# A change to a kernel

A Trainium2 kernel in raw Bass. Each change is traced through the code before it is run; then its result is given, and at the end why.

## The inputs

From the reference program:

~~~python
kernel_name = 'mk_seq_preln_d2_jaxref_r8_9f8cfd'
~~~

The reference program's inputs, by name, type and shape:

~~~text
L0_attn_x: float32 [4, 512, 256]
L0_attn_q_kernel: float32 [16, 256, 128]
L0_attn_kv_kernel: float32 [2, 8, 256, 128]
L0_attn_out_kernel: float32 [16, 128, 256]
L0_attn_q_norm_scale: float32 [128]
L0_attn_k_norm_scale: float32 [128]
L0_ffn_gate_w: float32 [16, 256]
L0_ffn_w1: float32 [16, 352, 256]
L0_ffn_w2: float32 [16, 256, 176]
L0_ffn_shared_w1: float32 [704, 256]
L0_ffn_shared_w2: float32 [256, 352]
L1_attn_Wq: float32 [256, 256]
L1_attn_Wk: float32 [256, 256]
L1_attn_Wv: float32 [256, 256]
L1_attn_Wo: float32 [256, 256]
L1_attn_bo: float32 [256]
L1_ffn_w1: float32 [1024, 256]
L1_ffn_b1: float32 [1024]
L1_ffn_w2: float32 [256, 1024]
L1_ffn_b2: float32 [256]
~~~

## The kernel

This version passes the check below. Parts that the changes do not touch are left out, as marked.

~~~python
from contextlib import ExitStack
import concourse.bass as bass
from concourse import mybir
F32 = mybir.dt.float32
F32R = mybir.dt.float32r
BF16 = mybir.dt.bfloat16
ALU = mybir.AluOpType
ACT = mybir.ActivationFunctionType
AX = mybir.AxisListType
I32 = mybir.dt.int32
P = 128
BATCHES, SEQ, D = 4, 512, 256
TT = SEQ // P
KT = D // P
NTILES = BATCHES * TT
# ... lines 16 to 20 left out
STEPS = GROUPS * TT
OLDER_STEPS = STEPS - GROUPS
K_RING, V_RING, PROB_RING, PART_RING = 2 * GROUPS, 4 * GROUPS, 4, 4
# ... lines 24 to 32 left out
PAIRS = HEADS1 // 2
# ... lines 34 to 37 left out
STACK_RING = 4
COPIES = ((0, 0, 1), (0, 1, 0))
STACK_ROWS = 3 * HD1
STACKED = 2 * 2 * 16
# ... lines 42 to 47 stand in the diff
QUANT_EPS = 1e-8
def build(nc, dram, out):
    with ExitStack() as ctx:
        def sem(name):
            return ctx.enter_context(nc.semaphore(name))
        def sb(name, shape, dt=F32, where=None):
            return (where or ctx).enter_context(nc.sbuf_tensor(name, shape, dt))
        ps = ctx.enter_context(nc.psum_tensor("ps", [P, 8, 512], F32))
        copies = dram["copies"]
        x_res = sb("x_res", [P, NTILES, D])
        xn = sb("xn", [P, TT, D])
        xnT = [sb(f"xnT_{part}", [P, KT, SEQ], F32R) for part in ("hi", "lo")]
        yT = sb("yT", [P, KT, SEQ])
# ... lines 61 to 67 left out
        spare = sb("spare", [P, 2])
# ... lines 69 to 95 left out
        stage = x_res[:, TT:NTILES, :].rearrange("p (s a) d -> p s (a d)", s=STAGES)
# ... lines 97 to 116 left out
        cpieces = sb("cpieces", [3 * PIECE, SEQ], BF16, part_b)
        sg = sb("sg", [P, SG_RING, SEQ], where=part_b)
        moe_act = [sb(f"moe_act_{part}", [P, 2, SEQ], F32R, part_b) for part in ("hi", "lo")]
        part_b.close()
        part_c = ExitStack()
# ... lines 122 to 127 stand in the diff
        stack = sb("stack", [P, 4], where=part_c)
        v1 = sb("v1", [P, TT, HEADS1 * VW], where=part_c)
        qk1 = [sb(f"qk1_{part}", [P, 2, 2, SEQ], F32R, part_c) for part in ("hi", "lo")]
        qst = sb("qst", [P, STACK_RING, SEQ], F32R, part_c)
        kst = sb("kst", [P, STACK_RING, SEQ], F32R, part_c)
        qsm = sb("qsm", [P, 2, SEQ], F32R, part_c)
        nm1 = sb("nm1", [P, 2, TT, P], where=part_c)
        early = pT1[:, 1].rearrange("p h c f -> p h (c f)")
        wqk1_in, wv1_in = early[:, 0, 0:KT * 2 * D], early[:, 1, 0:KT * D]
        oT1 = sb("oT1", [P, 2, SEQ], where=part_c)
        oinv = sb("oinv", [P, 2, TT, 4], where=part_c)
        otok = sb("otok", [P, TT, D], where=part_c)
        oTn = sb("oTn", [P, KT, SEQ], where=part_c)
        wm1 = sb("wm1", [P, KT, DFF], where=part_c)
        wm2 = sb("wm2", [P, HT, D], where=part_c)
        ones = sb("ones", [P, P], where=part_c)
        wabs = sb("wabs", [P, 2], where=part_c)
        wscl = sb("wscl", [P, 2], where=part_c)
        whalf = sb("whalf", [P, 2], where=part_c)
        wmhalf = sb("wmhalf", [P, 2], where=part_c)
        b1m = sb("b1m", [P, HT], where=part_c)
        b2m = sb("b2m", [P, KT], where=part_c)
        part_c.close()
        part_d = ExitStack()
        wt1 = sb("wt1", [P, KT, DFF], F32R, part_d)
        wt2 = sb("wt2", [P, HT, D], F32R, part_d)
        wneg = sb("wneg", [P, 2, KT * DFF], where=part_d)
        hact = sb("hact", [P, H_RING, SEQ], where=part_d)
        hact2 = [sb(f"hact_{part}", [P, H_RING, SEQ], F32R, part_d) for part in ("hi", "lo")]
# ... lines 157 to 176 left out
        xn_turned, xnT_high, xnT_ready = sem("xn_turned"), sem("xnT_high"), sem("xnT_ready")
# ... lines 178 to 197 left out
        yT_ready, y_turned, y_added = sem("yT_ready"), sem("y_turned"), sem("y_added")
        c_consts_ready, zero_set = sem("c_consts_ready"), sem("zero_set")
        v_ready, v_kept = sem("v_ready"), sem("v_kept")
        qk1_ready, qk1_high, qk1_split = sem("qk1_ready"), sem("qk1_high"), sem("qk1_split")
# ... lines 202 to 207 stand in the diff
        o1_ready, oT1_kept, o1_turned = sem("o1_ready"), sem("oT1_kept"), sem("o1_turned")
        o1_inv, o1_normed = sem("o1_inv"), sem("o1_normed")
        on_turned, oTn_ready, out1_ready = sem("on_turned"), sem("oTn_ready"), sem("out1_ready")
        out1_summed = sem("out1_summed")
        quant_step, wabs_summed, quantized = sem("quant_step"), sem("wabs_summed"), sem("quantized")
        h_ready, h_act, h_high, h_split, h_used = (
            sem("h_ready"), sem("h_act"), sem("h_high"), sem("h_split"), sem("h_used"))
        block = ctx.enter_context(nc.Block())
        def wait(eng, s, value):
            if not (isinstance(value, int) and value <= 0):
                eng.wait_ge(s, value)
# ... lines 219 to 230 left out
        def s1_slot(p):
            return 1 if p % (2 * TT * PAIRS) == 2 * TT * PAIRS - 1 else p % (2 * TT * PAIRS) % S1_RING
        def s1_age(p):
            age = 1
# ... lines 235 to 240 stand in the diff
        hidden_split = lambda f: f if f < HT else None
        hidden_age = lambda f: 2 if f < 2 else 3
        @block.sync
        def _(sp):
            sp.dma_start(ident[:], dram["c_ident"]).then_inc(consts_loaded, 16)
            sp.dma_start(x_res[:, 0, :], dram["x"][0, 0:P]).then_inc(x_loaded[0], 16)
            def load_chunk(j):
                if j >= STAGES + GROUPS:
                    sp.wait_ge(wo_split, j - STAGES - GROUPS + 1)
                elif j >= STAGES:
                    sp.wait_ge(wqkv_split, j - STAGES + 1)
                src = dram["wqkv"][:, j] if j < GROUPS else dram["wo0"][:, 4 * (j - GROUPS):4 * (j - GROUPS) + 4, :]
                sp.dma_start(stage[:, j % STAGES, :], src.rearrange("p c f -> p (c f)")).then_inc(chunk_loaded[j % STAGES], 16)
            load_chunk(0)
            load_chunk(1)
            sp.dma_start(qks[:, 0:2, :], dram["qs"].unsqueeze(0).unsqueeze(0).to_broadcast((P, 2, P))
                         ).then_inc(tables_loaded, 16)
            sp.dma_start(qks[:, 2, :], dram["ks"].unsqueeze(0).to_broadcast((P, P))).then_inc(tables_loaded, 16)
            sp.dma_start(cos_in, dram["c_cos"]).then_inc(tables_loaded, 16)
            sp.dma_start(sin_in, dram["c_sin"]).then_inc(tables_loaded, 16)
            sp.dma_start(older[:], dram["c_older"]).then_inc(older_loaded, 16)
            for j in range(2, STAGES):
                load_chunk(j)
            sp.dma_start(x_res[:, 1:TT, :], dram["x"][0, P:SEQ].rearrange("(t p) d -> p t d", p=P)).then_inc(x_loaded[1], 16)
            for j in range(STAGES, CHUNKS):
                load_chunk(j)
            sp.wait_ge(wo_split, CHUNKS - GROUPS)
            sp.dma_start(x_res[:, TT:NTILES, :], dram["x"][1:BATCHES].rearrange("b (t p) d -> p (b t) d", p=P)
                         ).then_inc(x_loaded[2], 16)
            wait(sp, out0_added, BATCHES * TT)
            sp.dma_start(gate_in, dram["gate"]).then_inc(gate_loaded, 16)
            for j in range(FT):
                if j >= 2:
                    sp.wait_ge(moe_split, j - 1)
                sp.dma_start(w1_in[:, j % 2], dram["w1moe"][:, j]).then_inc(moe_loaded[j % 2], 16)
                sp.dma_start(w2_in[:, j % 2, :], dram["w2moe"][:, j]).then_inc(moe_loaded[j % 2], 16)
            wait(sp, y_added, BATCHES * TT)
            sp.dma_start(wqk1_in, dram["wqk1"]).then_inc(wqk1_loaded, 16)
            sp.dma_start(stack[:], dram["c_stack"]).then_inc(c_rest_loaded, 16)
            sp.dma_start(wv1_in, dram["wv1"]).then_inc(wv1_loaded, 16)
            for name, dst in (("wo1", wo1), ("c_vones", v1)):
                sp.dma_start(dst[:], dram[name]).then_inc(c_rest_loaded, 16)
            sp.dma_start(bo1[:], dram["bo1"].unsqueeze(0).to_broadcast((P, D))).then_inc(c_rest_loaded, 16)
            for name, dst in (("wm1", wm1), ("wm2", wm2), ("b1m", b1m), ("b2m", b2m)):
# ... lines 285 to 291 stand in the diff
            def stack_pair(b, n):
                k = b * PAIRS + n
                if n % PAIRS_T == 0:
                    sp.wait_ge(copies_kept[n // PAIRS_T], KEPT_COPIES * (b + 1))
                if k >= STACK_RING:
                    sp.wait_ge(st_ready, (k - STACK_RING + 1) * 2 * TT)
                for which, dst in enumerate((qst, kst)):
                    for h in range(2):
                        sp.dma_start(dst[64 * h:64 * h + STACK_ROWS, n % STACK_RING, :].bitcast(F32),
                                     copies[b, n // PAIRS_T, which, n % PAIRS_T * 2 + h]
                                     ).then_inc(stacked[n % STACK_RING], 16)
            for b in range(BATCHES):
                keep_copies(b, 0)
                if b == 0:
                    sp.wait_ge(c_consts_ready, 3)
                for n in range(PAIRS):
# ... lines 308 to 310 left out
            for b in range(BATCHES):
                sp.wait_ge(y_added, (BATCHES + b + 1) * TT)
                sp.dma_start(out[b].rearrange("(t p) d -> p t d", p=P),
                             x_res[:, b * TT:(b + 1) * TT, :]).then_inc(out_stored, 16)
            sp.wait_ge(out_stored, 16 * BATCHES)
        @block.gpsimd
        def _(pool):
# ... lines 318 to 329 left out
            def split_wo(j):
                pool.wait_ge(chunk_high, j + 1)
                c = 4 * (j - GROUPS)
                nc.gpsimd.tensor_tensor(wo[1][:, c:c + 4, :].rearrange("p h f -> p (h f)"), stage[:, j % STAGES, :],
                                        wo[0][:, c:c + 4, :].rearrange("p h f -> p (h f)"), ALU.subtract).then_inc(wo_split, 1)
            def part_probT(b, n, new, old):
                m = n - 7
                if (new if m >= 0 else old) and not alone(m):
                    kb, s, r = b * STEPS + m, m % 2, m % PART_RING
                    pool.wait_ge(probT_ready, kb + 1)
                    if old or m >= PART_RING:
                        pool.wait_ge(attended, kb - PART_RING + 1)
                    if not isinstance(b, int):
                        nc.gpsimd.tensor_tensor(idle[:], minus_half[:, 0:1], minus_half[:, 0:1], ALU.add)
# ... lines 344 to 347 left out
            def attention_step(b, n, old, following):
# ... lines 349 to 353 left out
                nc.gpsimd.tensor_tensor(msq[:, s, :], ssum[:, s, :], eps_sum[:], ALU.add).then_inc(meaned, 1)
# ... lines 355 to 357 left out
                nc.gpsimd.tensor_tensor(rope1[:, s, :], rope1[:, s, :], rope2[:, s, :], ALU.add).then_inc(rotated, 1)
                if (following or t < TT - 1) and g == 2:
                    tile_rms(b, t + 1)
            def tables(t):
                h2 = HD0 // 2
                three = lambda table, half: table[:, t:t + 1, half].to_broadcast((P, 3, half.stop - half.start))
# ... lines 364 to 389 left out
            def add_bias(b):
                xs = x_res[:, b * TT:(b + 1) * TT, :]
                nc.gpsimd.tensor_tensor(xs, xs, bo1[:].unsqueeze(1).to_broadcast((P, TT, D)), ALU.add
                                        ).then_inc(bias_added, 1)
            pool.wait_ge(y_added, BATCHES * TT)
            nc.gpsimd.memset(vzero[:], 0.0).then_inc(zero_set, 1)
# ... lines 396 to 400 left out
            def norm_apply(i, b):
                pool.wait_ge(xn_turned, i * KT + 1)
                pool.wait_ge(ln_rstd, i + 1)
# ... lines 404 to 416 stand in the diff
        def _(dve):
            V = nc.vector
            def x_tile(b, t):
                return x_res[:, bass.ds(b * TT + t, 1), :].rearrange("p a d -> p (a d)")
            def norm_stats(i, b, tiles=range(TT)):
                for t in tiles:
                    V.bn_stats(bn_st[:, t, :], x_tile(b, t)).then_inc(ln_stats, 1)
                if TT - 1 in tiles:
                    dve.wait_ge(ln_stats, i * TT + TT)
                    V.memset(spare[:, 0:1], 0.0)
# ... lines 427 to 429 left out
                    V.tensor_scalar(ln_ve[:], bn_mv[:, :, 1], LN_EPS, None, ALU.add).then_inc(ln_var, 1)
            def norm_apply(i, b, tiles=range(TT)):
# ... lines 432 to 434 left out
                for t in tiles:
                    V.tensor_scalar(xn[:, t, :], x_tile(b, t), bn_mv[:, t, 0:1], ln_rs[:, t:t + 1],
                                    ALU.subtract, ALU.mult).then_inc(xn_ready, 1)
            def split_xnT(i):
                for c in range(KT):
                    dve.wait_ge(xnT_high, i * KT + c + 1)
                    V.tensor_tensor(xnT[1][:, c, :], ps[:, c, :], xnT[0][:, c, :], ALU.subtract
                                    ).then_inc(xnT_ready, 1)
            V.memset(spare[:, 0:1], 0.0).then_inc(xn_turned, 1)
            def tile_stats_of(b, t):
# ... lines 445 to 447 left out
                V.memset(spare[:, 0:1], 0.0)
                V.bn_aggr(bn_mv[:, i, :], bn_st[:, i, :]).then_inc(tile_aggr, 1)
                dve.wait_ge(tile_aggr, b * TT + t + 1)
                V.tensor_scalar(ln_ve[:, i:i + 1], bn_mv[:, i, 1:2], LN_EPS, None, ALU.add).then_inc(tile_var, 1)
            def tile_apply(b, t):
                i = t % TT
                dve.wait_ge(tile_rstd, b * TT + t + 1)
                V.tensor_scalar(xn[:, i, :], x_tile(b, t), bn_mv[:, i, 0:1], ln_rs[:, i:i + 1],
                                ALU.subtract, ALU.mult).then_inc(tile_normed, 1)
            def tile_low(b, t):
                at = slice(t % TT * P, (t % TT + 1) * P)
                dve.wait_ge(tile_high, b * TT + t + 1)
                V.tensor_tensor(xnT[1][:, :, at], ps[:, 2, 0:D].rearrange("p (c f) -> p c f", c=KT), xnT[0][:, :, at],
                                ALU.subtract).then_inc(tile_ready, 1)
# ... lines 462 to 465 left out
            def split_wqkv(g):
                dve.wait_ge(chunk_high, g + 1)
                V.tensor_tensor(wqkv[1][:, g].rearrange("p c f -> p (c f)"), stage[:, g % STAGES, :],
                                wqkv[0][:, g].rearrange("p c f -> p (c f)"), ALU.subtract).then_inc(wqkv_split, 1)
# ... lines 470 to 486 left out
            def attention_step(b, n, new, old, following):
                k0, t, g = b * STEPS, n // GROUPS, n % GROUPS
                valid = lambda m: new if m >= 0 else old
# ... lines 490 to 625 left out
            def add_half(b, half):
                dve.wait_ge(y_turned, b * 2 + half + 1)
                for t in (2 * half, 2 * half + 1):
                    V.tensor_tensor(x_tile(b, t), ps[:, 7, (t % 2) * D:(t % 2 + 1) * D], x_tile(b, t),
                                    ALU.add).then_inc(y_added, 1)
            def expert_step(b, j, new, old):
# ... lines 632 to 644 left out
                if m is not None and (new if m >= 0 else old):
# ... lines 646 to 654 left out
                    V.tensor_tensor(moe_act[1][:, m % FT % 2, :], sg[:, s, :], moe_act[0][:, m % FT % 2, :],
                                    ALU.subtract).then_inc(act_ready, 1)
                elif old and j == 2:
# ... lines 658 to 666 left out
            def split_moe(j):
                dve.wait_ge(moe_high, j + 1)
                V.tensor_tensor(w1moe[1][:, j], w1_in[:, j % 2], w1moe[0][:, j], ALU.subtract)
                V.tensor_tensor(w2moe[1][:, j, :], w2_in[:, j % 2, :], w2moe[0][:, j, :], ALU.subtract
                                ).then_inc(moe_split, 1)
            dve.wait_ge(gate_high, 1)
            V.tensor_tensor(gate[1][:], gate_in, gate[0][:], ALU.subtract).then_inc(gate_split, 1)
# ... lines 674 to 683 left out
            def split_weights(count, w, w_in):
                dve.wait_ge(wc_high, count)
                V.tensor_tensor(w[1][:].rearrange("p c f -> p (c f)"), w_in, w[0][:].rearrange("p c f -> p (c f)"),
                                ALU.subtract).then_inc(wc_split, 1)
            def split_tile(b, tile, which, bank=0):
                dve.wait_ge(qk1_high, b * 4 + (2 * tile + which + 1))
                V.tensor_tensor(qk1[1][:, tile, which, :], ps[:, bank, :], qk1[0][:, tile, which, :], ALU.subtract
                                ).then_inc(qk1_split, 1)
            split_weights(1, wqk1, wqk1_in)
            def pair_step(b, n, new, old, following):
                kb, kq, i_next = b * PAIRS, b * (PAIRS // 2), b + BATCHES + 1
                valid = lambda m: new if m >= 0 else old
                for i in range(2 * TT):
                    if new:
                        p = 2 * TT * n + i
                        h, t = i // TT, i % TT
                        dve.wait_ge(s1_ready, kb * 2 * TT + p + 1)
# ... lines 701 to 707 stand in the diff
                        if old or m >= 2:
# ... lines 709 to 728 stand in the diff
                        if u == 0 and old:
                            dve.wait_ge(on_turned, KT * b)
                        dve.wait_ge(o1_turned, kq + u + 1)
                        o4 = ps[:, 7, :].rearrange("p (t h c) -> p t h c", t=TT, h=4)
                        V.reciprocal(oinv[:, u % 2, :, :], o4[:, :, :, HD1]).then_inc(o1_inv, 1)
                        dve.wait_ge(o1_inv, kq + u + 1)
# ... lines 735 to 749 stand in the diff
            dve.wait_ge(c_rest_loaded, 4 * 16)
            V.tensor_scalar(kst[:].rearrange("p r f -> p (r f)"), vzero[:], stack[:, 0:1], None, ALU.add
                            ).then_inc(c_consts_ready, 1)
            split_weights(2, wv1, wv1_in)
# ... lines 754 to 763 left out
            def ternary_weights(i):
                V.tensor_scalar(wneg[:, i, :], flat[i], wmhalf[:, i:i + 1], None, ALU.is_lt).then_inc(quant_step, 1)
                dve.wait_ge(quant_step, 7 + i)
                V.scalar_tensor_tensor(tern[i], flat[i], whalf[:, i:i + 1], wneg[:, i, :], ALU.is_gt, ALU.subtract
                                       ).then_inc(quantized, 1)
            V.memset(ones[:], 1.0).then_inc(quant_step, 1)
            for n in range(PAIRS):
                pair_step(0, n, True, False, True)
                if n >= PAIRS - 2:
                    i = n - (PAIRS - 2)
                    dve.wait_ge(wd_loaded, 4 * 16)
                    V.tensor_reduce(wabs[:, i:i + 1], flat[i], AX.X, ALU.add, apply_absolute_value=True
                                    ).then_inc(quant_step, 1)
            with dve.Fori(1, BATCHES - 1) as b:
                for n in range(PAIRS):
                    pair_step(b, n, True, True, True)
            for n in range(PAIRS):
                pair_step(BATCHES - 1, n, True, True, False)
            def mlp_step(b, f, new, old, following):
                i_next = b + 2 * BATCHES + 1
                if following and f == 2:
                    norm_stats(i_next, b + 1)
                if following and f == 4:
                    norm_apply(i_next, b + 1)
                m = hidden_split(f)
                if m is not None and (new if m >= 0 else old):
                    k, s = b * HT + m, m % HT % H_RING
                    dve.wait_ge(h_high, k + 1)
                    V.tensor_tensor(hact2[1][:, s, :], hact[:, s, :], hact2[0][:, s, :], ALU.subtract
                                    ).then_inc(h_split, 1)
                if following and f == HT:
                    split_xnT(i_next)
                if old and f in (2, 3):
                    half, i = f - 2, b + BATCHES - 1
                    dve.wait_ge(y_turned, i * 2 + half + 1)
                    for t in (2 * half, 2 * half + 1):
                        V.tensor_tensor(x_tile(b - 1, t), ps[:, 6 + half, (t % 2) * D:(t % 2 + 1) * D],
                                        x_tile(b - 1, t), ALU.add).then_inc(y_added, 1)
            for n in range(TAIL1):
                pair_step(BATCHES, n, False, True, False)
                if n == 0:
                    ternary_scales()
                    ternary_weights(0)
                if n == 1:
# ... lines 808 to 814 stand in the diff
            for f in range(HT + 1):
                mlp_step(BATCHES - 1, f, True, True, False)
            for f in range(4):
                mlp_step(BATCHES, f, False, True, False)
        @block.scalar
        def _(act):
            A = nc.scalar.activation
            def keep_xnT(i):
                for c in range(KT):
                    act.wait_ge(xn_turned, i * KT + c + 2)
                    A(xnT[0][:, c, :], ps[:, c, :], ACT.Copy).then_inc(xnT_high, 1)
            def tile_keep(b, t):
                at = slice(t % TT * P, (t % TT + 1) * P)
                act.wait_ge(tile_turned, b * TT + t + 1)
                A(xnT[0][:, :, at], ps[:, 2, 0:D].rearrange("p (c f) -> p c f", c=KT), ACT.Copy).then_inc(tile_high, 1)
            tile_keep(0, 0)
            def split_chunk(j):
# ... lines 832 to 834 left out
                A(dst, stage[:, j % STAGES, :], ACT.Copy).then_inc(chunk_high, 1)
            split_chunk(0)
            split_chunk(1)
            def attention_step(b, n, new, old, following):
                k0, t, g = b * STEPS, n // GROUPS, n % GROUPS
                valid = lambda m: new if m >= 0 else old
                m = n - 7
                if valid(m):
# ... lines 843 to 848 left out
                    A(probT[:, s], ps[:, 5, 0:2 * P].rearrange("p (h f) -> p h f", h=2), ACT.Copy).then_inc(probT_ready, 1)
                m = n - 9
                if valid(m):
# ... lines 852 to 855 left out
                    A(enc[0][:, s, :], ps[:, 6, 0:2 * P], ACT.Copy).then_inc(enc_high, 1)
                if new:
# ... lines 858 to 861 left out
                    A(sq[:, s, :], ps[:, s, 0:3 * P], ACT.Square).then_inc(squared, 1)
                    if old:
                        act.wait_ge(attended, k - V_RING + GROUPS + 1)
                    A(v0[:, n % V_RING, :], ps[:, s, 3 * P:4 * P], ACT.Copy).then_inc(v0_kept, 1)
                m = n - 2
                if valid(m):
                    k = k0 + m
                    act.wait_ge(qk_turned, k + 1)
                    A(qkT[:, m % K_RING, :, :], ps[:, 2, 0:3 * P].rearrange("p (h f) -> p h f", h=3), ACT.Copy
                      ).then_inc(qkT_ready, 1)
                if new and (following or t < TT - 1) and g == 5:
# ... lines 873 to 900 left out
            def split_moe(j):
                act.wait_ge(moe_loaded[j % 2], 32 * (j // 2 + 1))
                A(w1moe[0][:, j], w1_in[:, j % 2], ACT.Copy)
                A(w2moe[0][:, j, :], w2_in[:, j % 2, :], ACT.Copy).then_inc(moe_high, 1)
            def expert_step(b, j, new, old):
                if new and isinstance(b, int) and j + 2 < FT:
# ... lines 907 to 910 left out
                if m is not None and (new if m >= 0 else old):
# ... lines 912 to 916 left out
                    A(moe_act[0][:, m % FT % 2, :], sg[:, sg_slot(m), :], ACT.Copy).then_inc(act_high, 1)
                if new and j == FT:
                    keep_xnT(b + 1)
                if new and j == 0:
                    act.wait_ge(route_step, b * ROUTE + 4 + 2)
                    A(gexp, lg[:], ACT.Exp).then_inc(gate_exp, 1)
                if new and j < FT and j not in (2, 3):
                    silu(b, j, old)
                if old and j == 1:
                    act.wait_ge(y_used, b * FT)
                    for c in range(KT):
                        A(yT[:, c, :], ps[:, 4 + c, :], ACT.Copy).then_inc(yT_ready, 1)
            def silu(b, j, old):
# ... lines 930 to 933 left out
                A(sg[:, sg_slot(j), :], ps[:, j % 2, :], ACT.Silu).then_inc(silu_ready, 1)
            act.wait_ge(gate_loaded, 16)
            A(gate[0][:], gate_in, ACT.Copy).then_inc(gate_high, 1)
# ... lines 937 to 945 left out
            def split_weights(loaded, w, w_in):
                act.wait_ge(loaded, 16)
                A(w[0][:].rearrange("p c f -> p (c f)"), w_in, ACT.Copy).then_inc(wc_high, 1)
            def split_tile(b, tile, which, bank=0, old=True):
                if old and which == 0:
                    act.wait_ge(copies_kept[tile], KEPT_COPIES * b)
                act.wait_ge(qk1_ready, b * 4 + (2 * tile + which + 1))
                A(qk1[0][:, tile, which, :], ps[:, bank, :], ACT.Copy).then_inc(qk1_high, 1)
            def keep_values(b, half, old):
                if old and half == 0:
                    act.wait_ge(o1_ready, b * (PAIRS // 2))
                act.wait_ge(v_ready, 2 * b + half + 1)
# ... lines 958 to 963 stand in the diff
                for i in range(2 * TT):
                    m = n - 1 if i >= TT else n - 2
                    if valid(m):
                        e = (i - TT) % (2 * TT)
                        h, c, u = e // TT, e % TT, m // 2
                        if e == 0 and m % 2 == 0 and (old or m >= 4):
                            act.wait_ge(o1_ready, kq + u - 1)
# ... lines 971 to 990 stand in the diff
                        if old or u >= 2:
                            act.wait_ge(o1_turned, kq + u - 1)
                        A(oT1[:, u % 2, :], ps[:, 6, :], ACT.Copy).then_inc(oT1_kept, 1)
            split_tile(0, 0, 0, 0, False)
            split_tile(0, 0, 1, 1, False)
            split_weights(wv1_loaded, wv1, wv1_in)
            act.wait_ge(c_rest_loaded, 4 * 16)
            for n in range(PAIRS):
                pair_step(0, n, True, False, True)
            with act.Fori(1, BATCHES - 1) as b:
                for n in range(PAIRS):
                    pair_step(b, n, True, True, True)
            for n in range(PAIRS):
                pair_step(BATCHES - 1, n, True, True, False)
            act.wait_ge(wd_loaded, 4 * 16)
            def mlp_step(b, f, new, old, following):
                if new and f < HT:
# ... lines 1008 to 1011 left out
                    A(hact[:, s, :], ps[:, 2 + f % 2, :], ACT.Gelu, bias=b1m[:, f:f + 1]).then_inc(h_act, 1)
# ... lines 1013 to 1015 left out
                    A(hact2[0][:, s, :], hact[:, s, :], ACT.Copy).then_inc(h_high, 1)
                if following and f == HT:
                    keep_xnT(b + 2 * BATCHES + 1)
                if old and f == 0:
                    act.wait_ge(h_used, b * HT)
                    for c in range(KT):
                        A(yT[:, c, :], ps[:, 4 + c, :], ACT.Identity, bias=b2m[:, c:c + 1]).then_inc(yT_ready, 1)
# ... lines 1023 to 1033 left out
        def _(pe):
# ... lines 1035 to 1054 left out
            def attention_step(b, n, new, old, following):
                k0 = b * STEPS
                valid = lambda m: new if m >= 0 else old
# ... lines 1058 to 1159 left out
            def expert_step(b, j, new, old):
# ... lines 1161 to 1181 left out
                if new and j == 0:
                    pe.wait_ge(xnT_ready, b * KT + KT)
# ... lines 1184 to 1189 left out
                if new and j < FT:
# ... lines 1191 to 1194 left out
                    for half in range(2):
                        for c in range(KT):
                            ins = split_product(ps[:, 2 * half + j % 2, :], [w[:, j, c, half, :] for w in w1moe],
                                                [x[:, c, :] for x in xnT], c == 0, c == KT - 1)
# ... lines 1199 to 1229 left out
            def project_tile(b, tile, which, bank=0):
                at = which * D + tile * P
                for c in range(KT):
                    ins = split_product(ps[:, bank, :], [w[:, c, at:at + P] for w in wqk1],
                                        [x[:, c, :] for x in xnT], c == 0, c == KT - 1)
                ins.then_inc(qk1_ready, 1)
            def project_values(b, half):
                for t in (2 * half, 2 * half + 1):
                    for c in range(KT):
                        ins = split_product(ps[:, 0, t % 2 * D:(t % 2 + 1) * D], [x[:, c, t * P:(t + 1) * P] for x in xnT],
# ... lines 1240 to 1247 left out
            def turn_out(b, c):
                for t in range(TT):
                    ins = T(ps[:, 0, t * P:(t + 1) * P], otok[:, t, c * P:(c + 1) * P], ident[:])
                ins.then_inc(on_turned, 1)
            def project_out(b, half):
                for t in (2 * half, 2 * half + 1):
                    for c in range(KT):
                        ins = MM(ps[:, 0, (t % 2) * D:(t % 2 + 1) * D],
# ... lines 1256 to 1262 stand in the diff
                        k, p = kb + n, 2 * TT * n + i
                        h, t = i // TT, i % TT
                        rows = slice(64 * h, 64 * h + 64)
                        if i == 0:
                            pe.wait_ge(stacked[n % STACK_RING], STACKED * (b * 2 + n // STACK_RING + 1))
                        if old or p >= s1_age(p):
                            pe.wait_ge(s1_max, kb * 2 * TT + p - s1_age(p) + 1)
                        MM(ps[:, 1 + s1_slot(p), :], qst[rows, n % STACK_RING, t * P:(t + 1) * P],
                           kst[rows, n % STACK_RING, :], start=True, stop=True).then_inc(s1_ready, 1)
                    m = n - 1 if i >= TT else n - 2
                    if valid(m):
                        e = (i - TT) % (2 * TT)
                        k = kb + m
                        h, c = e // TT, e % TT
                        rows = slice(64 * h, 64 * h + 64)
                        if e == 0:
                            pe.wait_ge(qsm_ready, k + 1)
                        if old or m >= 1 or e >= 2:
# ... lines 1281 to 1287 stand in the diff
                        if old or m >= 1:
                            pe.wait_ge(qsm_ready, k)
                        if n % 2 == 1 and valid((n - 5) // 2):
                            pe.wait_ge(o1_normed, kq + (n - 5) // 2 + 1)
# ... lines 1292 to 1295 left out
                    if valid(u) and i in ((5, 7) if n % 2 else (1, 3)):
                        c = (i - 5) // 2 if n % 2 else 2 + i // 2
                        if c == 0:
                            if old or u >= 1:
                                pe.wait_ge(oT1_kept, kq + u)
                            if u == 0:
                                pe.wait_ge(v_kept, 2 * b + 2)
                        pe.wait_ge(p1_ready, (kb + 2 * u + 1) * 2 * TT + TT + c + 1)
                        for h in range(4):
                            col = (4 * (u % (PAIRS // 2)) + h) * VW
# ... lines 1306 to 1310 left out
                    if n % 2 == 0 and valid((n - 4) // 2) and i == 6:
                        u = (n - 4) // 2
                        pe.wait_ge(oT1_kept, kq + u + 1)
                        if valid(n - 1):
                            pe.wait_ge(qsm_ready, kb + n)
                        else:
                            pe.wait_ge(o1_normed, kq + u)
# ... lines 1318 to 1373 stand in the diff
                project_tile(0, 0, which, which)
            for n in range(PAIRS):
                pair_step(0, n, True, False, True)
            with pe.Fori(1, BATCHES - 1) as b:
                for n in range(PAIRS):
                    pair_step(b, n, True, True, True)
            for n in range(PAIRS):
                pair_step(BATCHES - 1, n, True, True, False)
            def mlp_step(b, f, new, old, following):
                def down(m):
# ... lines 1384 to 1388 left out
                            ins = MM(ps[:, 4 + c, :], wt2[:, m % HT, c * P:(c + 1) * P],
                                     hact2[part][:, m % HT % H_RING, :], start=m % HT == 0 and part == 1,
                                     stop=m % HT == HT - 1 and part == 0)
# ... lines 1392 to 1404 stand in the diff
                        for part in (1, 0):
                            ins = MM(ps[:, 2 + f % 2, :], wt1[:, c, f * P:(f + 1) * P], xnT[part][:, c, :],
                                     start=c == 0 and part == 1, stop=c == KT - 1 and part == 0)
# ... lines 1408 to 1410 left out
                if old and f in (2, 3):
                    half, i = f - 2, b + BATCHES - 1
                    pe.wait_ge(yT_ready, i * KT + KT)
                    for t in (2 * half, 2 * half + 1):
                        for c in range(KT):
                            ins = T(ps[:, 6 + half, (t % 2) * D + c * P:(t % 2) * D + (c + 1) * P],
                                    yT[:, c, t * P:(t + 1) * P], ident[:])
                    ins.then_inc(y_turned, 1)
            for n in range(TAIL1):
# ... lines 1420 to 1426 stand in the diff
                        pe.wait_ge(quantized, 2)
                    mlp_step(0, f, True, False, True)
            with pe.Fori(1, BATCHES - 1) as b:
# ... lines 1430 to 1435 left out
def kernel(**inputs):
# ... lines 1437 to 1454 left out
    for half in range(2):
        up[half, 0:EXPERTS * INTER] = w1[:, half * INTER:(half + 1) * INTER, :].reshape(-1, D)
        up[half, EXPERTS * INTER:FEATS] = s1[half * SHARED:(half + 1) * SHARED]
# ... lines 1458 to 1472 left out
    angle = np.arange(SEQ, dtype=np.float32)[:, None] / np.float32(10000.0) ** frac
# ... lines 1474 to 1502 left out
~~~

## The check

Each version is built for the chip and then run in the instruction-level simulator with its race detector on. The run must end, and the outputs must be finite and agree with the reference within bounds. A version can fail by a data race, a semaphore race, a deadlock, NaN or inf, wrong values, a read of memory that it has not written, or a refusal by the build. The simulator fills memory that was never written with NaN and refuses most reads of bytes that still belong to an earlier tile.

## Change 1, to the kernel above

~~~diff
--- before.py
+++ after.py
@@ -42,6 +42,7 @@
 KEPT_COPIES = 2 * 3 * 16
 S1_RING = 3
 SCALE1 = 0.25
+RAW_USES, FIRST_USES, LAST_USES = 8, 6, 6
 DFF = 1024
 HT = DFF // P
 H_RING = 3
@@ -122,6 +123,7 @@
         wqk1 = [sb(f"wqk1_{part}", [P, KT, 2 * D], F32R, part_c) for part in ("hi", "lo")]
         wv1 = [sb(f"wv1_{part}", [P, KT, D], F32R, part_c) for part in ("hi", "lo")]
         vzero = sb("vzero", [P, STACK_RING * SEQ], where=part_c)
+        raw = vzero[:].rearrange("p (r f) -> p r f", r=STACK_RING)[:, 0:2, :]
         pT1 = sb("pT1", [P, 2, 4, TT, SEQ], where=part_c)
         wo1 = sb("wo1", [P, KT, D], where=part_c)
         bo1 = sb("bo1", [P, D], where=part_c)
@@ -202,6 +204,7 @@
         stacked = [sem(f"stacked{i}") for i in range(STACK_RING)]
         copies_kept = [sem(f"copies_kept{tile}") for tile in range(2)]
         bias_added = sem("bias_added")
+        raw_kept, raw_used = sem("raw_kept"), sem("raw_used")
         s1_ready, s1_max = sem("s1_ready"), sem("s1_max")
         m_turned, qsm_ready = sem("m_turned"), sem("qsm_ready")
         st_ready, p1_ready = sem("st_ready"), sem("p1_ready")
@@ -235,6 +238,10 @@
             while s1_slot(p - age) != s1_slot(p):
                 age += 1
             return age
+        def raw_before(b):
+            if isinstance(b, int) and b in (0, BATCHES):
+                return 0 if b == 0 else FIRST_USES + RAW_USES * (BATCHES - 2) + LAST_USES
+            return b * RAW_USES - (RAW_USES - FIRST_USES)
         MLP_AFTER = {2: (0,), 3: (1, 2, 3, 4, 5, 6, 7, 8)}
         TAIL1 = 4
         hidden_used = lambda f: -1 if f == 0 else f - 2 if f >= 2 else None
@@ -285,7 +292,10 @@
                 sp.dma_start(dst[:], dram[name]).then_inc(wd_loaded, 16)
             def keep_copies(b, tile):
                 for which in range(2):
-                    sp.wait_ge(qk1_split, b * 4 + 2 * tile + which + 1)
+                    if b == 0 and tile == 0:
+                        sp.wait_ge(qk1_split, which + 1)
+                    else:
+                        sp.wait_ge(raw_used, (raw_before(b) if tile else raw_before(b - 1) + 4) + which + 1)
                     for copy, part in enumerate(COPIES[which]):
                         sp.dma_start(copies[b, tile, which, :, copy * HD1:(copy + 1) * HD1, :],
                                      qk1[part][:, tile, which, :].bitcast(F32)).then_inc(copies_kept[tile], 16)
@@ -404,13 +414,37 @@
                 for t in range(TT):
                     nc.gpsimd.tensor_scalar(xn[:, t, :], x_res[:, b * TT + t, :], bn_mv[:, t, 0:1], ln_rs[:, t:t + 1],
                                             ALU.subtract, ALU.mult).then_inc(xn_ready, 1)
+            def low_part(b, off, parts, high, highs):
+                pool.wait_ge(raw_kept, raw_before(b) + off + 1)
+                pool.wait_ge(high, highs)
+                nc.gpsimd.tensor_tensor(parts[1], raw[:, off % 2, :], parts[0], ALU.subtract).then_inc(raw_used, 1)
+            def low_tile(b, off, batch, tile, which):
+                low_part(b, off, [x[:, tile, which, :] for x in qk1], qk1_high, batch * 4 + 2 * tile + which + 1)
+            def add_out(b, off, half):
+                pool.wait_ge(raw_kept, raw_before(b) + off + 1)
+                xs = x_res[:, (b - 1) * TT + 2 * half:(b - 1) * TT + 2 * half + 2, :].rearrange("p t d -> p (t d)")
+                nc.gpsimd.tensor_tensor(xs, raw[:, off % 2, :], xs, ALU.add).then_inc(raw_used, 1)
             for b in range(BATCHES):
                 i = b + BATCHES + 1
+                for which in range(2):
+                    low_tile(b, which, b, 1, which)
                 rstd(i)
                 norm_apply(i, (b + 1) % BATCHES)
                 if b + 1 < BATCHES:
                     pool.wait_ge(xn_ready, i * TT + TT)
                     add_bias(b + 1)
+                for c in range(KT):
+                    low_part(b, 2 + c, [x[:, c, :] for x in xnT], xnT_high, i * KT + c + 1)
+                if b + 1 < BATCHES:
+                    for which in range(2):
+                        low_tile(b, 4 + which, b + 1, 0, which)
+                if b >= 1:
+                    if b == 1:
+                        pool.wait_ge(bias_added, BATCHES - 1)
+                    for half in range(2):
+                        add_out(b, (6 if b + 1 < BATCHES else 4) + half, half)
+            for half in range(2):
+                add_out(BATCHES, half, half)
             with pool.Fori(2 * BATCHES + 1, 3 * BATCHES) as i:
                 rstd(i)
         @block.vector
@@ -701,7 +735,7 @@
                         col = 64 * h + MAX_ROW
                         V.tensor_reduce(nm1[:, n % 2, t, col:col + 1], ps[:, 1 + s1_slot(p), :], AX.X, ALU.max,
                                         negate=True).then_inc(s1_max, 1)
-                    if i == 2 and valid(n - 1):
+                    if i == 1 and valid(n - 1):
                         m = n - 1
                         k = kb + m
                         dve.wait_ge(m_turned, k + 1)
@@ -709,20 +743,13 @@
                             dve.wait_ge(st_ready, (k - 1) * 2 * TT)
                         V.tensor_tensor(qsm[:, m % 2, :], ps[:, 7, :], qst[:, m % STACK_RING, :], ALU.add
                                         ).then_inc(qsm_ready, 1)
-                    if new and (n, i) in ((0, 6), (1, 4)):
-                        split_tile(b, 1, n)
-                    if following and (n, i) in ((6, 0), (6, 4)):
-                        split_tile(b + 1, 0, i // 4)
                     if new and n == 1 and i % 2 == 1:
                         if i == 1:
+                            if not following:
+                                dve.wait_ge(raw_used, raw_before(2))
                             dve.wait_ge(xn_ready, i_next * TT)
                             V.memset(spare[:, 1:2], 0.0)
                         norm_stats(i_next, (b + 1) % BATCHES, (i // 2,))
-                    if new and n == 5 and i in (0, 4):
-                        c = i // 4
-                        dve.wait_ge(xnT_high, i_next * KT + c + 1)
-                        V.tensor_tensor(xnT[1][:, c, :], ps[:, 0, :], xnT[0][:, c, :], ALU.subtract
-                                        ).then_inc(xnT_ready, 1)
                     if i == 2 * TT - 1 and n % 2 == 0 and valid((n - 4) // 2):
                         u = (n - 4) // 2
                         c0 = (u % (PAIRS // 2)) * 4 * HD1
@@ -735,15 +762,6 @@
                         V.tensor_tensor(otok[:, :, c0:c0 + 4 * HD1].rearrange("p t (h c) -> p t h c", h=4),
                                         o4[:, :, :, 0:HD1], oinv[:, u % 2, :, :].unsqueeze(3).to_broadcast((P, TT, 4, HD1)),
                                         ALU.mult).then_inc(o1_normed, 1)
-                    if old and (n, i) in (((7, 0), (7, 4)) if new else ((3, 5), (3, 7))):
-                        half = i // 4 if new else i // 7
-                        xs = x_res[:, bass.ds((b - 1) * TT + 2 * half, 2), :]
-                        dve.wait_ge(out1_ready, 2 * b - 1 + half)
-                        if half == 0:
-                            dve.wait_ge(bias_added, b)
-                            V.memset(spare[:, 1:2], 0.0)
-                        V.tensor_tensor(xs, ps[:, 0, :].rearrange("p (t d) -> p t d", t=2), xs, ALU.add
-                                        ).then_inc(out1_summed, 1)
             split_tile(0, 0, 0, 0)
             split_tile(0, 0, 1, 1)
             dve.wait_ge(zero_set, 1)
@@ -808,7 +826,7 @@
                     ternary_weights(1)
                 for f in MLP_AFTER.get(n, ()):
                     mlp_step(0, f, True, False, True)
-            dve.wait_ge(out1_summed, 2 * BATCHES)
+            dve.wait_ge(raw_used, raw_before(BATCHES) + 2)
             with dve.Fori(1, BATCHES - 1) as b:
                 for f in range(HT + 1):
                     mlp_step(b, f, True, True, True)
@@ -958,6 +976,9 @@
                 A(v1[:, 2 * half:2 * half + 2, :].rearrange("p t (h c) -> p t h c", h=HEADS1)[:, :, :, 0:HD1],
                   ps[:, 0, :].rearrange("p (t h c) -> p t h c", t=2, h=HEADS1), ACT.Copy).then_inc(v_kept, 1)
             split_weights(wqk1_loaded, wqk1, wqk1_in)
+            def keep_raw(b, off):
+                wait(act, raw_used, raw_before(b) + off - 1)
+                A(raw[:, off % 2, :], ps[:, 0, :], ACT.Copy).then_inc(raw_kept, 1)
             def pair_step(b, n, new, old, following):
                 kb, kq = b * PAIRS, b * (PAIRS // 2)
                 valid = lambda m: new if m >= 0 else old
@@ -971,20 +992,27 @@
                         act.wait_ge(st_ready, (kb + m) * 2 * TT + e + 1)
                         A(pT1[:, u % 2, 2 * (m % 2) + h, c, :], ps[:, 4 + e % 2, :], ACT.Exp, scale=SCALE1
                           ).then_inc(p1_ready, 1)
-                    if new and (n, i) in ((0, 4), (1, 2)):
+                    if new and (n, i) in ((0, 5), (1, 3)):
                         split_tile(b, 1, n, 0, old)
-                    if following and (n, i) in ((5, 6), (6, 2)):
-                        split_tile(b + 1, 0, n - 5)
-                    if new and (n, i) in ((2, 6), (3, 2)):
+                        keep_raw(b, n)
+                    if new and (n, i) in ((2, 5), (3, 0)):
                         keep_values(b, n - 2, old)
-                    if new and (n, i) in ((4, 6), (5, 2)):
-                        j, c = b + BATCHES + 1, n - 4
+                    if old and (n, i) in (((3, 2), (3, 4)) if new else ((3, 0), (3, 2))):
+                        c = i // 2 - 1 if new else i // 2
+                        act.wait_ge(on_turned, KT * b - 1 + c)
+                        A(oTn[:, c, :], ps[:, 0, :], ACT.Copy).then_inc(oTn_ready, 1)
+                    if new and (n, i) in ((3, 6), (4, 0)):
+                        j, c = b + BATCHES + 1, n - 3
                         act.wait_ge(xn_turned, j * KT + c + 2)
                         A(xnT[0][:, c, :], ps[:, 0, :], ACT.Copy).then_inc(xnT_high, 1)
-                    if old and (n, i) in (((3, 6), (4, 2)) if new else ((3, 0), (3, 2))):
-                        c = n - 3 if new else i // 2
-                        act.wait_ge(on_turned, KT * b - 1 + c)
-                        A(oTn[:, c, :], ps[:, 0, :], ACT.Copy).then_inc(oTn_ready, 1)
+                        keep_raw(b, 2 + c)
+                    if following and (n, i) in ((4, 5), (5, 3)):
+                        split_tile(b + 1, 0, n - 4)
+                        keep_raw(b, n)
+                    if old and (n, i) in (((6, 5), (7, 3)) if new else ((3, 4), (3, 6))):
+                        half = n - 6 if new else i // 2 - 2
+                        act.wait_ge(out1_ready, 2 * b - 1 + half)
+                        keep_raw(b, half if not new else 6 + half if following else 4 + half)
                     if n % 2 == 0 and i == 5 and valid((n - 4) // 2):
                         u = (n - 4) // 2
                         act.wait_ge(o1_ready, kq + u + 1)
@@ -1256,7 +1284,7 @@
                                  oTn[:, c, t * P:(t + 1) * P], wo1[:, c, :], start=c == 0, stop=c == KT - 1)
                 ins.then_inc(out1_ready, 1)
             def pair_step(b, n, new, old, following):
-                kb, kq, i_next = b * PAIRS, b * (PAIRS // 2), b + BATCHES + 1
+                kb, kq, i_next, before = b * PAIRS, b * (PAIRS // 2), b + BATCHES + 1, raw_before(b)
                 valid = lambda m: new if m >= 0 else old
                 for i in range(2 * TT):
                     if new:
@@ -1281,7 +1309,7 @@
                             pe.wait_ge(p1_ready, k * 2 * TT + e - 1)
                         MM(ps[:, 4 + e % 2, :], kst[rows, m % STACK_RING, c * P:(c + 1) * P], qsm[rows, m % 2, :],
                            start=True, stop=True).then_inc(st_ready, 1)
-                    if i == 2 and valid(n - 1):
+                    if i == 1 and valid(n - 1):
                         m = n - 1
                         k = kb + m
                         pe.wait_ge(s1_max, (k + 1) * 2 * TT)
@@ -1318,56 +1346,54 @@
                         for t in range(TT):
                             ins = T(ps[:, 7, t * P:(t + 1) * P], oT1[:, u % 2, t * P:(t + 1) * P], ident[:])
                         ins.then_inc(o1_turned, 1)
-                    if new and (n, i) == (0, 3):
-                        if not old:
+                    if new and (n, i) == (0, 5):
+                        if old:
+                            pe.wait_ge(raw_kept, before)
+                        else:
                             pe.wait_ge(qk1_split, 2)
                         project_tile(b, 1, 0)
-                    if new and (n, i) == (1, 1):
-                        pe.wait_ge(qk1_split, b * 4 + 3)
+                    if new and (n, i) == (1, 3):
+                        pe.wait_ge(raw_kept, before + 1)
                         project_tile(b, 1, 1)
                     if new and (n, i) == (2, 5):
                         if not old:
                             pe.wait_ge(wc_split, 2)
-                        pe.wait_ge(qk1_split, b * 4 + 4)
+                        pe.wait_ge(raw_kept, before + 2)
                         project_values(b, 0)
-                    if new and (n, i) == (3, 1):
+                    if new and (n, i) == (3, 0):
                         pe.wait_ge(v_kept, 2 * b + 1)
                         project_values(b, 1)
-                    if old and (n, i) == ((3, 5) if new else (3, 0)):
+                    if old and (n, i) == ((3, 2) if new else (3, 0)):
                         if new:
                             pe.wait_ge(v_kept, 2 * b + 2)
                         pe.wait_ge(o1_normed, kq)
                         turn_out(b - 1, 0)
-                    if old and (n, i) == ((4, 1) if new else (3, 2)):
+                    if old and (n, i) == ((3, 4) if new else (3, 2)):
                         pe.wait_ge(oTn_ready, KT * b - 1)
                         turn_out(b - 1, 1)
-                    if new and (n, i) == (4, 5):
+                    if new and (n, i) == (3, 6):
                         if old:
                             pe.wait_ge(oTn_ready, KT * b)
                         else:
                             pe.wait_ge(v_kept, 2)
                         turn_chunk(i_next, 0)
-                    if new and (n, i) == (5, 1):
-                        pe.wait_ge(xnT_ready, i_next * KT + 1)
+                    if new and (n, i) == (4, 0):
+                        pe.wait_ge(raw_kept, before + 3)
                         turn_chunk(i_next, 1)
-                    if following and (n, i) == (5, 5):
-                        pe.wait_ge(xnT_ready, i_next * KT + KT)
+                    if following and (n, i) == (4, 5):
+                        pe.wait_ge(raw_used, before + 4)
                         project_tile(b + 1, 0, 0)
-                    if following and (n, i) == (6, 1):
-                        pe.wait_ge(qk1_split, b * 4 + 5)
+                    if following and (n, i) == (5, 3):
+                        pe.wait_ge(raw_kept, before + 5)
                         project_tile(b + 1, 0, 1)
                     if old and (n, i) == ((6, 5) if new else (3, 4)):
-                        if following:
-                            pe.wait_ge(qk1_split, b * 4 + 6)
-                        elif new:
-                            pe.wait_ge(xnT_ready, i_next * KT + KT)
+                        if new:
+                            pe.wait_ge(raw_kept, before + (6 if following else 4))
                         pe.wait_ge(oTn_ready, KT * b)
                         project_out(b - 1, 0)
-                    if old and (n, i) == ((7, 1) if new else (3, 6)):
-                        pe.wait_ge(out1_summed, 2 * b - 1)
+                    if old and (n, i) == ((7, 3) if new else (3, 6)):
+                        pe.wait_ge(raw_kept, before + (1 if not new else 7 if following else 5))
                         project_out(b - 1, 1)
-                if old and new and n == PAIRS - 1:
-                    pe.wait_ge(out1_summed, 2 * b)
             pe.wait_ge(xnT_ready, BATCHES * KT + KT)
             pe.wait_ge(wc_split, 1)
             for which in range(2):
@@ -1392,13 +1418,17 @@
                     ins.then_inc(h_used, 1)
                 m = hidden_used(f)
                 if following and f == HT:
+                    if not old:
+                        pe.wait_ge(raw_kept, raw_before(BATCHES) + 2)
                     turn_xn(b + 2 * BATCHES + 1)
                 if f in (0, HT) and (new if m >= 0 else old):
                     down(m)
                 if new and f < HT:
                     k = b * HT + f
-                    if f == 0:
-                        pe.wait_ge(xnT_ready, (b + 2 * BATCHES) * KT + KT)
+                    if f == 0 and not old:
+                        pe.wait_ge(raw_used, raw_before(BATCHES - 1) + 4)
+                    elif f == 0:
+                        pe.wait_ge(xnT_ready, (b + BATCHES) * KT + KT)
                     if old or f >= 2:
                         pe.wait_ge(h_act, k - 1)
                     for c in range(KT):
@@ -1420,7 +1450,7 @@
                 pair_step(BATCHES, n, False, True, False)
                 if n == 0:
                     pe.wait_ge(quant_step, 3)
-                    pe.wait_ge(xnT_ready, 2 * BATCHES * KT + KT)
+                    pe.wait_ge(raw_used, raw_before(BATCHES - 1) + 4)
                     MM(ps[:, 1, 0:2], ones[:], wabs[:], start=True, stop=True).then_inc(wabs_summed, 1)
                 for f in MLP_AFTER.get(n, ()):
                     if f == 0:
~~~

### Trace

1. Hunks in order.
   - Constants: `RAW_USES, FIRST_USES, LAST_USES = 8, 6, 6`.
   - `raw`: a view of slots 0 and 1 of `vzero`.
   - Semaphores `raw_kept`, `raw_used`; count helper `raw_before`.
   - SP `keep_copies`: waits move from `qk1_split` to `raw_used`, except for the first tile.
   - Pool: `low_part`, `low_tile`, `add_out` read `raw` and write `qk1[1]`, `xnT[1]`, `x_res`.
   - DVE: qsm step moves to i == 1. Its bank 0 splits and residual adds go. A `raw_used` wait is added at n == 1 and one before the MLP loop.
   - ACT: `keep_raw` copies bank 0 into `raw`; the bank 0 schedule is reordered.
   - PE: bank 0 waits move to `raw_kept`/`raw_used`; the max turn moves to i == 1; MLP waits are changed.

2. Counts. `raw_before` gives 0 for b=0, 6 for b=1, 14 for b=2, 22 for b=3, and 6+16+6 = 28 for b=4. ACT's middle-batch offsets run (0,5) 0, (1,3) 1, (3,6) 2, (4,0) 3, (4,5) 4, (5,3) 5, (6,5) 6, (7,3) 7. Pool consumes offsets 0 to 7 in the same order. Batch 0 uses 0 to 5, batch 3 uses 0 to 3 and then 4 and 5, and the tail uses 0 and 1. All totals agree. `keep_raw` waits for `raw_before(b) + off - 1`, the release of the same slot two uses earlier, so the two-slot ring closes.

3. Legality. Pool's operands are `raw`, `qk1`, `xnT` and `x_res`, all in SBUF. The Trainium skill's PSUM page bars GpSimd from PSUM; ACT makes that move instead. `xs` is 2 x 256 = 512 wide, the same as a `raw` slot.

4. First write of `raw`, against the zero fill and its readers. Pool's memset signals `zero_set`, and DVE reads `vzero` into `kst` with `c_consts_ready`. SP waits `c_consts_ready, 3` before stacking pairs, PE waits `stacked` at i == 0, and `project_tile(b, 1, 0)` follows at (0,5). ACT waits `qk1_ready` from that project before its first copy. The printed `vzero` reader is ordered.

5. Does bank 0 stay safe? In batch 1, PE at (0,5) waits `raw_kept` 6, at (1,3) 7, at (2,5) 8; `v_kept` and `oTn_ready` carry it to (3,6). At (4,0) it waits 9 and at (4,5) `raw_used` 10, meaning both low halves of `xnT` are written. Then 11, 12 and 13 follow. Each new PE write comes after ACT has copied the previous contents. Closed.

6. Could the max turn at i == 1 deadlock? PE waits `s1_max, (k + 1) * 2 * TT`, all of pair n-1, which DVE produced before its step n. DVE then waits `m_turned`. For odd n the bank 7 wait is for `o1_normed`, given at i == 7 of the previous even step. No cycle is seen.

7. Residual adds and norms. In batch 3, DVE waits `raw_used` 14 before `norm_stats` of batch 0. Count 14 ends the b=1 group whose last two uses are `add_out` on batch 0. For the MLP, `xnT_ready` no longer gets four middle indices of KT = 2, so `(b + BATCHES) * KT + KT` gives 12 at b=1: 10 from before plus 2 from `split_xnT(9)`. Closed.

8. Who else owns the bytes of `raw`? Byte offsets per partition from the start of part_c: `wqk1` is two of 2 x 512 x 4 = 4096, so 0 to 8192. `wv1` is two of 2048, so 8192 to 12288. `vzero` is 4 x 512 x 4 = 8192, so 12288 to 20480. `raw`, slots 0 and 1, is 12288 to 16384. `part_c.close()` comes before part_d, whose first tensors are `wt1` (2 x 1024 x 4 = 8192, 0 to 8192) and `wt2` (8 x 256 x 4 = 8192, 8192 to 16384). With freed space reused from the same base, `raw` lies exactly over the upper half of `wt2`, m = 4 to 7. Before the change `vzero` was dead long before `wt2` was written; now it lives through the tail.

9. When is `wt2` written? DVE runs `ternary_weights(1)` in tail step n == 1, and its `scalar_tensor_tensor(tern[i], ...)` produces the second ternary weight. The definition of `tern` is left out, but `wt2` is the second ternary weight that PE reads in `down`, and PE gates the MLP on `quantized, 2`.

10. Is that write ordered after Pool's reads of `raw` in batch 3? Offsets 4 and 5 are copied by ACT at (6,5) and (7,3), and Pool's `add_out` releases them as `raw_used` 27 and 28. In the tail, PE waits `raw_used, raw_before(BATCHES - 1) + 4` = 26 before the `wabs` product. DVE reaches `ternary_weights(1)` through `wabs_summed`, `quant_step` and the attention semaphores from PE. Its own wait, `raw_before(BATCHES) + 2` = 30, comes only after the whole tail. ACT's waits for 27 and 28 are in tail step 3. Pool's next signals towards DVE, from `rstd`, serve norms used in the MLP steps after n == 3. So nothing printed orders DVE's write of `wt2` after Pool's reads for counts 27 and 28.

11. Can the opposite order hold? Pool's `add_out` waits only for `raw_kept`, so it does not wait for `quantized` either. The pair, a Pool read of bytes 12288 to 16384 and a DVE write of 8192 to 16384, is unordered both ways. Pool usually runs early, but no semaphore says so.

12. What follows in the tail? At (3,4) and (3,6) ACT's `keep_raw(BATCHES, 0)` and `(BATCHES, 1)` write the same 4 KiB. PE passed `quantized, 2` at f == 0 after n == 2, so these ACT writes come after the ternary weights and overwrite them. `down(4)` to `down(7)` would then read projection data under the name `wt2`: an earlier tile's bytes, or wrong values if read. This fault is certain, but later in the run.

13. Weighing. The counts, ring and bank 0 handoffs hold. The failure is the lifetime of `raw` under `wt2`. It is met first as DVE's unordered write in tail step 1 against Pool's last batch 3 reads, which a race detector should report as a data race. If that pair went unreported, the next outcome would be the stale read of `wt2` by PE. The forecast is a data race.

Verdict before the run: it fails with a data race (chance of passing: 5 in 100).

### Result

The version failed with a data race.

~~~text
RaceCondition: Single-core race (core 0)
WRITE(wt2) without proper synchronization with prior op READ(vzero) which is Pool instruction #722, but this WRITE is only synchronized with Pool instructions through #721.
Prior Instruction I-1677 :  PL TensorTensor wait:S[raw_kept]>=27 out=[dt.float32@x_res_set+2048:[[4096, 128], [1, 512]]] in=[dt.float32@vzero_set:[[2048, 128], [1, 512]], dt.float32@x_res_set+2048:[[4096, 128], [1, 512]]] op=AluOpType.add  update:S[raw_used]++1
Current Instruction I-5881 : DVE TensorScalarPtr wait:S[quant_step]>=8 out=[dt.float32r@wt2_set:[[2048, 128], [1, 2048]]] in=[dt.float32@wm2_set:[[2048, 128], [1, 2048]], dt.float32@whalf_set+1:[[2, 128], [1, 1]], dt.float32@wneg_set+2048:[[4096, 128], [1, 2048]]] op0=AluOpType.is_gt reverse0=False op1=AluOpType.subtract reverse1=False apply_transpose=False is_tensor_scalar_addr=False is_scalar_tensor_tensor=True is_tensor_tensor_scan=False negate_second_output=False  update:S[quantized]++1
~~~

## Trying a fix

Steps 8 to 11 found this fault: `raw` lies under `wt2`, and DVE's I-5881 follows Pool only through #721, while I-1677, #722, still reads `vzero` after `raw_kept` 27. A repair can give `raw` bytes outside `part_d`'s printed tensors through tail step 3; the equally large `qst` can trade places.

~~~diff
--- before.py
+++ after.py
@@ -123,6 +123,5 @@
         wqk1 = [sb(f"wqk1_{part}", [P, KT, 2 * D], F32R, part_c) for part in ("hi", "lo")]
         wv1 = [sb(f"wv1_{part}", [P, KT, D], F32R, part_c) for part in ("hi", "lo")]
-        vzero = sb("vzero", [P, STACK_RING * SEQ], where=part_c)
-        raw = vzero[:].rearrange("p (r f) -> p r f", r=STACK_RING)[:, 0:2, :]
+        qst = sb("qst", [P, STACK_RING, SEQ], F32R, part_c)
         pT1 = sb("pT1", [P, 2, 4, TT, SEQ], where=part_c)
         wo1 = sb("wo1", [P, KT, D], where=part_c)
@@ -131,5 +130,6 @@
         v1 = sb("v1", [P, TT, HEADS1 * VW], where=part_c)
         qk1 = [sb(f"qk1_{part}", [P, 2, 2, SEQ], F32R, part_c) for part in ("hi", "lo")]
-        qst = sb("qst", [P, STACK_RING, SEQ], F32R, part_c)
+        vzero = sb("vzero", [P, STACK_RING * SEQ], where=part_c)
+        raw = vzero[:].rearrange("p (r f) -> p r f", r=STACK_RING)[:, 0:2, :]
         kst = sb("kst", [P, STACK_RING, SEQ], F32R, part_c)
         qsm = sb("qsm", [P, 2, SEQ], F32R, part_c)
~~~

The printed `part_d` tensors end at 51200 bytes and `vzero` now starts above 100000, so the tail's copies no longer meet `wt2`. Space is unchanged. `qst` now lies under `wt2` and `wneg`, but DVE makes its last read in tail step 0, before both writes, and has waited for every score product. Left-out `part_d` tensors, left-out uses of `qst`, or a hidden fault in the later tail could still fail. A pass is likely. Chance of passing: 82 in 100.

The patched version passed the check.

The run confirms the cure: the later copies of the tail pass too, with `raw` away from `wt2` and no order or space added. The trade gives up nothing of the change. It does not show the hazard on hardware, since neither version was run on a chip. That `part_d` ends below `vzero` rests on its printed tensors, and left-out uses of `qst` were guessed to be harmless; the check reported neither.

## Why change 1 failed

The deciding rule comes from the code and the message: bytes freed by `part_c.close()` belong to `part_d`, so every use of the old tensor on the same bytes must be ordered before the first write of the new one there.

Before the change, the printed uses of `vzero` ended with the fill of `kst`, and DVE added the residuals itself, straight from PSUM. The change gave those bytes readers on Pool through the tail.

A chip would be harmed too (not run). In tail step 3 ACT's `keep_raw` writes those bytes after PE passed `quantized, 2`, destroying `wt2` chunks 4 to 7 before `down` uses them.

The trace in hindsight. Step 10 decided it: PE's wait for 26 stops one Pool use short of 27, which the message bears out. Step 8's overlap rested on the allocator reusing the same base, and step 9 on the left-out definition of `tern`; the message settles both. Steps 2, 5 and 7 recount correctly: 0, 6, 14, 22, 28 for the ring, and 12 for `xnT_ready`. Step 12's second fault, ACT overwriting `wt2`, was not reported, as the run stopped at the race. The patched version lacks it, since `raw` there no longer lies under `wt2`.

To carry over. When a change gives a dead scratch tensor a new, longer use as a view, work out which later-phase tensor takes its bytes, and check that every write there is ordered after all uses of the view on the same bytes, directly or through other engines, by waits whose counts cover the last use. Check also that no use of the view comes while the later tensor is live.
